# Vector-engine preparation schedule in chunk 0: where the gate/up coefficients are computed, and the order of the down-weight butterflies and splits

A Trainium2 kernel in raw Bass, reviewed for correctness before it was run.

## The reference

~~~python
import numpy as np
import jax
import jax.numpy as jnp
def _softmax(x, axis=-1):
    return jax.nn.softmax(x, axis=axis)
def _gelu(x):
    return jax.nn.gelu(x, approximate=True)
def _silu(x):
    return jax.nn.silu(x)
def _sigmoid(x):
    return jax.nn.sigmoid(x)
def _layernorm(x, axis=-1, eps=1e-05):
    m = jnp.mean(x, axis=axis, keepdims=True)
    v = jnp.var(x, axis=axis, keepdims=True)
    return (x - m) / jnp.sqrt(v + eps)
def _scatter_add(tgt, idx, src, axis=0):
    return tgt.at[idx].add(src)
def _segment_sum(src, seg, n):
    return jax.ops.segment_sum(src, seg, n)
kernel_name = 'mk_recurrent_d1_jaxref_r4_6749d9'
def setup_inputs(seed: int=0):
    np.random.seed(seed)
    _w = jnp.asarray
    def _L0_attn_setup():
        import jax, jax.numpy as jnp
        import numpy as np
        D_MODEL = 512
        N_HEADS = 16
        HEAD_DIM = D_MODEL // N_HEADS
        SCALE = HEAD_DIM ** (-0.5)
        key = jax.random.key(seed)
        ks = jax.random.split(key, 9)
        B, L, D = (4, 1024, D_MODEL)
        s = 1.0 / np.sqrt(D)
        inp = {'x': jax.random.normal(ks[0], (B, L, D), dtype=jnp.float32)}
        inp['Wq'] = jax.random.normal(ks[1], (D, D), dtype=jnp.float32) * s
        inp['bq'] = jnp.zeros((D,), dtype=jnp.float32)
        inp['Wk'] = jax.random.normal(ks[2], (D, D), dtype=jnp.float32) * s
        inp['bk'] = jnp.zeros((D,), dtype=jnp.float32)
        inp['Wv'] = jax.random.normal(ks[3], (D, D), dtype=jnp.float32) * s
        inp['bv'] = jnp.zeros((D,), dtype=jnp.float32)
        inp['Wo'] = jax.random.normal(ks[4], (D, D), dtype=jnp.float32) * s
        inp['bo'] = jnp.zeros((D,), dtype=jnp.float32)
        return inp
    _L0_attn_in = _L0_attn_setup()
    def _L0_ffn_setup():
        import jax, jax.numpy as jnp
        import numpy as np
        HIDDEN = 512
        INTER = 2048
        SCALE = 64.0
        def fwht(x):
            orig_shape = x.shape
            n = orig_shape[-1]
            x = x.reshape(-1, n)
            h = 1
            while h < n:
                x = x.reshape(-1, n // (2 * h), 2, h)
                a, b = (x[:, :, 0, :], x[:, :, 1, :])
                x = jnp.stack([a + b, a - b], axis=2).reshape(-1, n)
                h *= 2
            return (x / jnp.sqrt(jnp.asarray(n, x.dtype))).reshape(orig_shape)
        key = jax.random.key(seed)
        ks = jax.random.split(key, 8)
        inp = jax.random.normal(ks[0], (4, 512, HIDDEN), dtype=jnp.float32)
        SU_ug = jnp.where(jax.random.bernoulli(ks[1], 0.5, (HIDDEN,)), 1.0, -1.0).astype(jnp.float32)
        SU_dp = jnp.where(jax.random.bernoulli(ks[2], 0.5, (INTER,)), 1.0, -1.0).astype(jnp.float32)
        Wscale_ug = jax.random.uniform(ks[3], (2 * INTER,), jnp.float32, 0.5, 1.5)
        Wscale_dp = jax.random.uniform(ks[4], (HIDDEN,), jnp.float32, 0.5, 1.5)
        W_up = jax.random.normal(ks[5], (INTER, HIDDEN), dtype=jnp.float32) * 0.02
        W_gate = jax.random.normal(ks[6], (INTER, HIDDEN), dtype=jnp.float32) * 0.02
        W_down = jax.random.normal(ks[7], (HIDDEN, INTER), dtype=jnp.float32) * 0.02
        return {'input': inp, 'SU_ug': SU_ug, 'SU_dp': SU_dp, 'Wscale_ug': Wscale_ug, 'Wscale_dp': Wscale_dp, 'W_up': W_up, 'W_gate': W_gate, 'W_down': W_down}
    _L0_ffn_in = _L0_ffn_setup()
    _d = {'L0_attn_x': _L0_attn_in['x'], 'L0_attn_Wq': _L0_attn_in['Wq'], 'L0_attn_bq': _L0_attn_in['bq'], 'L0_attn_Wk': _L0_attn_in['Wk'], 'L0_attn_bk': _L0_attn_in['bk'], 'L0_attn_Wv': _L0_attn_in['Wv'], 'L0_attn_bv': _L0_attn_in['bv'], 'L0_attn_Wo': _L0_attn_in['Wo'], 'L0_attn_bo': _L0_attn_in['bo'], 'L0_ffn_SU_ug': _L0_ffn_in['SU_ug'], 'L0_ffn_SU_dp': _L0_ffn_in['SU_dp'], 'L0_ffn_Wscale_ug': _L0_ffn_in['Wscale_ug'], 'L0_ffn_Wscale_dp': _L0_ffn_in['Wscale_dp'], 'L0_ffn_W_up': _L0_ffn_in['W_up'], 'L0_ffn_W_gate': _L0_ffn_in['W_gate'], 'L0_ffn_W_down': _L0_ffn_in['W_down']}
    _x0 = _d['L0_attn_x']
    _d['L0_attn_x'] = jax.random.normal(jax.random.fold_in(jax.random.key(seed), 1), (8, 512, 512), dtype=_x0.dtype)
    del _x0
    return _d
def reference(L0_attn_x, L0_attn_Wq, L0_attn_bq, L0_attn_Wk, L0_attn_bk, L0_attn_Wv, L0_attn_bv, L0_attn_Wo, L0_attn_bo, L0_ffn_SU_ug, L0_ffn_SU_dp, L0_ffn_Wscale_ug, L0_ffn_Wscale_dp, L0_ffn_W_up, L0_ffn_W_gate, L0_ffn_W_down):
    def _L0_attn_ref(x, Wq, bq, Wk, bk, Wv, bv, Wo, bo):
        import jax, jax.numpy as jnp
        import numpy as np
        D_MODEL = 512
        N_HEADS = 16
        HEAD_DIM = D_MODEL // N_HEADS
        SCALE = HEAD_DIM ** (-0.5)
        B, L, D = x.shape
        H, Hd = (N_HEADS, HEAD_DIM)
        q = jnp.einsum('bld,ed->ble', x, Wq) + bq
        k = jnp.einsum('bld,ed->ble', x, Wk) + bk
        v = jnp.einsum('bld,ed->ble', x, Wv) + bv
        phi_q = jax.nn.elu(q) + 1.0
        phi_k = jax.nn.elu(k) + 1.0
        phi_q = phi_q.reshape(B, L, H, Hd)
        phi_k = phi_k.reshape(B, L, H, Hd)
        v = v.reshape(B, L, H, Hd)
        kv_sum = jnp.cumsum(phi_k * v, axis=1)
        context = (phi_q * kv_sum).reshape(B, L, D) * SCALE
        return jnp.einsum('bld,ed->ble', context, Wo) + bo
    def _L0_ffn_ref(input, SU_ug, SU_dp, Wscale_ug, Wscale_dp, W_up, W_gate, W_down):
        import jax, jax.numpy as jnp
        import numpy as np
        HIDDEN = 512
        INTER = 2048
        SCALE = 64.0
        def fwht(x):
            orig_shape = x.shape
            n = orig_shape[-1]
            x = x.reshape(-1, n)
            h = 1
            while h < n:
                x = x.reshape(-1, n // (2 * h), 2, h)
                a, b = (x[:, :, 0, :], x[:, :, 1, :])
                x = jnp.stack([a + b, a - b], axis=2).reshape(-1, n)
                h *= 2
            return (x / jnp.sqrt(jnp.asarray(n, x.dtype))).reshape(orig_shape)
        n = SU_ug.shape[0]
        x = input.reshape(-1, n)
        x = fwht(x * SU_ug) / SCALE
        x_up = x @ W_up.T * (Wscale_ug[:INTER] * SCALE)
        x_gate = x @ W_gate.T * (Wscale_ug[INTER:] * SCALE)
        x = jax.nn.silu(x_gate) * x_up
        x = fwht(x * SU_dp) / SCALE
        x = x @ W_down.T * (Wscale_dp * SCALE)
        return x.reshape(input.shape)
    x = L0_attn_x
    xn = _layernorm(x, axis=-1)
    s = _L0_attn_ref(xn, L0_attn_Wq, L0_attn_bq, L0_attn_Wk, L0_attn_bk, L0_attn_Wv, L0_attn_bv, L0_attn_Wo, L0_attn_bo)
    g = _silu(_L0_ffn_ref(xn, L0_ffn_SU_ug, L0_ffn_SU_dp, L0_ffn_Wscale_ug, L0_ffn_Wscale_dp, L0_ffn_W_up, L0_ffn_W_gate, L0_ffn_W_down))
    x = x + s * g
    return x
_drawn_inputs = setup_inputs
def setup_inputs(seed=0):
    import zlib
    import numpy as np
    out = dict(_drawn_inputs(seed))
    spreads = {'L0_attn_bq': (0.0, 0.305),
     'L0_attn_bk': (0.0, 0.281),
     'L0_attn_bv': (0.0, 0.1),
     'L0_attn_bo': (0.0, 0.8)}
    factors = {}
    for name, (base, spread) in spreads.items():
        noise = np.random.default_rng([zlib.crc32(name.encode()), seed]).standard_normal(out[name].shape)
        drawn = base * np.exp(spread * noise) if base else spread * noise
        out[name] = jnp.asarray(drawn.astype(out[name].dtype))
    for name, factor in factors.items():
        out[name] = (out[name] * factor).astype(out[name].dtype)
    return out
~~~

## The kernel before

This version passed the check below.

Parts that the change does not touch are left out, as marked.

~~~python
from contextlib import ExitStack
import concourse.bass as bass
from concourse import mybir
F32 = mybir.dt.float32
F16 = mybir.dt.float16
BF16 = mybir.dt.bfloat16
I32 = mybir.dt.int32
ALU = mybir.AluOpType
ACT = mybir.ActivationFunctionType
AX_X = mybir.AxisListType.X
REDUCE_MAX = bass.bass_isa.ReduceOp.max
P = 128
CHUNKS, T, D = 8, 512, 512
F = 2048
HEAD_DIM = D // 16
KB = D // P
TB = T // P
NI = F // P
BLOCKS = F // 512
EPS = 1e-5
X_SCALE = 1024.0
TOP = 14
TINY = 27
TINY_ROOT = 77
TINY_SQUARE = 2.0 ** -100
EXPONENT = 0x7F800000
BK, BV, BQ, SU_UG, SU_DP, WS_GATE, WS_UP = 0, 4, 8, 12, 16, 32, 48
VECS = 64
K, V, Q, O = range(4)
SQUARED = (K, Q, O)
M_SU, M_GATE, M_UP, M_DOWN, M_COEF = range(4, 9)
MAXIMA = 9
GATE, UP = 0, 1
UNITS = [(b, m) for b in range(BLOCKS) for m in (GATE, UP)]
GROUPS = NI // KB
EARLY = 2
AHEAD = EARLY * KB
MARGIN = 1.02
HI, LO = 0, 1
def build(nc, x, wk_t, wv_t, wq_t, wo_t, gate_t, up_t, down_t, vecs, rows, ident_in, hada_in, out):
    with ExitStack() as ctx:
        def sb(name, shape, dt=F32):
            return ctx.enter_context(nc.sbuf_tensor(name, shape, dt))
        def sem(name):
            return ctx.enter_context(nc.semaphore(name))
# ... lines 46 to 72 left out
        raw_attn = [ctx_f[:, :, :],
                    ctx_s[:, :, :, :].rearrange("p s k n -> p (s k n)").bitcast(F32)
                    .rearrange("p (k n) -> p k n", k=KB),
                    x_res[:, :, :], x_res[:, :, :]]
        vec = sb("vec", [P, VECS])
        row = sb("row", [P, 2, D])
        bo_row, ws_dp_row = row[:, 0, :], row[:, 1, :]
        ident = sb("ident", [P, P])
        hada = sb("hada", [P, P])
        amax = sb("amax", [P, MAXIMA])
        amax_all = sb("amax_all", [P, MAXIMA])
        norms = sb("norms", [P, 2 * NI])
        down_sums = sb("down_sums", [P, GROUPS])
        half = sb("half", [P, 2 * NI])
        ones = sb("ones", [P, 1], BF16)
        pw = sb("pw", [P, NI])
        s_attn, i_attn = sb("s_attn", [P, 4]), sb("i_attn", [P, 4])
        s_ug, i_ug = sb("s_ug", [P, 2]), sb("i_ug", [P, 2])
        coef_ug = sb("coef_ug", [P, 2, KB])
        bound = sb("bound", [P, NI])
        s_h, i_h = sb("s_h", [P, NI]), sb("i_h", [P, NI])
# ... lines 94 to 104 left out
        ring = [ctx.enter_context(nc.psum_tensor(f"ring{i}", [P, 512], F32)) for i in range(4)]
        down_ps = [ctx.enter_context(nc.psum_tensor(f"down{i}", [P, 512], F32)) for i in range(TB)]
# ... lines 107 to 119 left out
        pool_passed, dve_passed = sem("pool_passed"), sem("dve_passed")
        max_ready, max_all_ready = sem("max_ready"), sem("max_all_ready")
        attn_bounded, pool_step = sem("attn_bounded"), sem("pool_step")
        attn_hi, attn_split = sem("attn_hi"), sem("attn_split")
        flown = sem("flown")
        hada_done, ffn_hi, ffn_split = sem("hada_done"), sem("ffn_hi"), sem("ffn_split")
        coef_ready = sem("coef_ready")
        var_ready, rstd_ready = sem("var_ready"), sem("rstd_ready")
        xn_ready, xp_done, xt_hi, xt_ready = sem("xn_ready"), sem("xp_done"), sem("xt_hi"), sem("xt_ready")
# ... lines 129 to 145 left out
        DOWN_AT = part_at(EARLY - 1, UP) + KB
# ... lines 147 to 149 left out
        def _(sp):
# ... lines 151 to 164 left out
            load_attn(K, wk_t)
            sp.dma_start(vec[:, :], vecs).then_inc(consts_loaded, 16)
            load_attn(V, wv_t)
            load_attn(Q, wq_t)
# ... lines 169 to 193 left out
        def _(pool):
# ... lines 195 to 205 left out
            def weight_max(n, a, b):
                pool.wait_ge(max_ready, n + 1)
                pool.partition_all_reduce(amax_all[:, a:b], amax[:, a:b], P, REDUCE_MAX) \
                    .then_inc(max_all_ready, 1)
            def attn_bound(m):
                n = SQUARED.index(m) + 1
                pool.wait_ge(attn_squared, n)
                pool.partition_all_reduce(amax_all[:, m:m + 1], amax[:, m:m + 1], P, REDUCE_MAX) \
                    .then_inc(pool_step, 1)
                pool.wait_ge(pool_step, n)
                pool.tensor_tensor(amax_all[:, m:m + 1], amax_all[:, m:m + 1], half[:, 0:1], ALU.pow) \
                    .then_inc(attn_bounded, 1)
            rstd_of(0)
            attn_bound(K)
            weight_max(0, V, V + 1)
            attn_bound(Q)
            weight_max(1, M_SU, M_SU + 1)
            pool.wait_ge(norms_read, 1)
            pool.tensor_tensor(norms[:, :], norms[:, :], half[:, :], ALU.pow).then_inc(norms_ready, 1)
            weight_max(2, M_GATE, M_UP + 1)
            weight_max(3, M_COEF, M_COEF + 1)
            weight_max(4, M_DOWN, M_DOWN + 1)
            pool.wait_ge(max_all_ready, 5)
            pool.tensor_tensor(amax_all[:, M_DOWN:M_DOWN + 1], amax_all[:, M_DOWN:M_DOWN + 1], half[:, 0:1],
                               ALU.pow).then_inc(down_bounded, 1)
            ctx_max_of(0)
# ... lines 232 to 238 left out
        def _(act):
# ... lines 240 to 265 left out
            def evict_qkv(c):
                for f in range(KB):
                    for j, m in enumerate((K, V, Q)):
# ... lines 269 to 277 left out
                        if m == V:
                            if not (isinstance(c, int) and c == 0 and f == 0):
                                act.wait_ge(v_used, 4 * c + f)
                            act.activation(v_sb[:, :], bank[:, :], ACT.Identity,
                                           bias=vec[:, BV + f:BV + f + 1], scale=unscale).then_inc(v_evicted, 1)
                            continue
                        e, r, b, done = (e_k, r_k, BK, k_evicted) if m == K else (e_q, r_q, BQ, q_evicted)
                        if not (isinstance(c, int) and c == 0 and f == 0):
                            act.wait_ge(ctx_made, 4 * c + f)
                        act.activation(e[:, :], bank[:, :], ACT.Exp, bias=vec[:, b + f:b + f + 1], scale=unscale)
                        act.activation(r[:, :], bank[:, :], ACT.Relu, bias=vec[:, b + f:b + f + 1],
                                       scale=unscale).then_inc(done, 1)
            def split_part(b, m):
                for k in range(KB):
# ... lines 292 to 294 left out
                    act.activation(ug[:, m, b, k, HI, :], bank[:, :], ACT.Copy,
                                   scale=coef_ug[:, m, k:k + 1]).then_inc(ffn_hi, 1)
            def silu_gates(c):
                first = isinstance(c, int) and c == 0
                for i in range(NI):
                    if first and i in (1, 2):
                        split_part(1, i - 1)
                    if first and i == 6:
                        act.wait_ge(coef_ready, 6)
                        split_down(0)
                    if first and i == 7:
# ... lines 306 to 308 left out
                    if first and i == AHEAD:
                        split_part(2, GATE)
                        split_part(2, UP)
                    act.wait_ge(gate_done, 16 * c + i + 1)
                    if not (isinstance(c, int) and c == 0 and i < 2):
# ... lines 314 to 320 left out
                    if first and i == 12:
                        act.wait_ge(coef_ready, 7)
                        split_attn(O)
            def silu_outs(c):
# ... lines 325 to 334 left out
            for m in (K, V, Q):
                act.wait_ge(coef_ready, m + 1)
                split_attn(m)
                if m == K:
                    square_attn(Q)
            act.wait_ge(consts_loaded, 48)
            evict_qkv(0)
            act.wait_ge(coef_ready, 4)
            split_part(0, GATE)
            split_part(0, UP)
            act.wait_ge(coef_ready, 5)
            silu_gates(0)
            xt_high(1)
# ... lines 348 to 357 left out
        def _(dve):
            class Chain:
                def __init__(self, counter, base):
                    self.counter, self.base, self.n = counter, base, 0
                def after(self, ins):
                    self.n += 1
                    ins.then_inc(self.counter, 1)
                    dve.wait_ge(self.counter, self.base + self.n)
            prep = Chain(prep_step, 0)
            def pow2(chain, src, factor, scale, inverse, least=TINY):
                t = pw[:, 0:src.free_size()]
                chain.after(dve.tensor_scalar(t, src, factor, None, ALU.mult))
                chain.after(dve.tensor_scalar(t.bitcast(I32), t.bitcast(I32), EXPONENT, None, ALU.bitwise_and))
                chain.after(dve.tensor_scalar(inverse.bitcast(I32), t.bitcast(I32), float(least << 23),
                                              -float(TOP << 23), ALU.max, ALU.add))
                chain.after(dve.tensor_scalar(scale.bitcast(I32), inverse.bitcast(I32), -1.0,
                                              float(254 << 23), ALU.mult, ALU.add))
            def absmax(dst, src):
# ... lines 376 to 378 left out
            def ln_stats(c, chain):
                if not (isinstance(c, int) and c == 0):
                    dve.wait_ge(x_ln_loaded, 16 * c)
                for t in range(TB):
                    if isinstance(c, int) and c == 0:
                        dve.wait_ge(x_first_loaded[t], 16)
                    last = dve.bn_stats(stats[:, t, :], x_ln[:, t, :])
                chain.after(last)
                dve.sem_inc(dve_passed, 1)
                for t in range(TB):
                    last = dve.bn_aggr(mean_var[:, t, :], stats[:, t, :])
                chain.after(last)
                dve.tensor_scalar(var_eps[:, :], mean_var[:, :, 1], EPS, None, ALU.add).then_inc(var_ready, 1)
            def ln_scale(c, chain):
                dve.wait_ge(rstd_ready, c + 1)
                chain.after(dve.tensor_scalar(rstd[:, :], rstd[:, :], X_SCALE, None, ALU.mult))
            def normalise(t):
                dve.tensor_scalar(x_ln[:, t, :], x_ln[:, t, :], mean_var[:, t, 0:1], rstd[:, t:t + 1],
# ... lines 397 to 402 left out
            def attention(c, chain, between=()):
                for f in range(KB):
                    if 0 < f <= len(between):
                        between[f - 1]()
                    dve.wait_ge(k_evicted, 4 * c + f + 1)
                    chain.after(dve.scalar_tensor_tensor(e_k[:, :], e_k[:, :], 1.0, r_k[:, :], ALU.min, ALU.add))
                    dve.wait_ge(v_evicted, 4 * c + f + 1)
                    dve.tensor_tensor(e_k[:, :], e_k[:, :], v_sb[:, :], ALU.mult).then_inc(v_used, 1)
                    dve.wait_ge(v_used, 4 * c + f + 1)
                    dve.tensor_tensor_scan(r_k[:, :], e_k[:, :], e_k[:, :], 0.0, ALU.add, ALU.bypass)
                    dve.wait_ge(q_evicted, 4 * c + f + 1)
                    chain.after(dve.scalar_tensor_tensor(e_q[:, :], e_q[:, :], 1.0, r_q[:, :], ALU.min, ALU.add))
                    dve.tensor_tensor(ctx_f[:, f, :], e_q[:, :], r_k[:, :], ALU.mult).then_inc(ctx_made, 1)
                    if not between:
# ... lines 417 to 419 left out
            def ctx_absmax(c, f, chain):
                dve.wait_ge(ctx_made, 4 * c + f + 1)
                chain.after(absmax(ctx_max[:, f:f + 1], ctx_f[:, f, :]))
            def ctx_absmax_all(chain):
                dve.tensor_reduce(ctx_max[:, KB:KB + 1], ctx_max[:, 0:KB], AX_X, ALU.max).then_inc(ctx_max_ready, 1)
            def ctx_scale(c, chain):
                dve.wait_ge(ctx_max_all_ready, c + 1)
                pow2(chain, ctx_max_all[:, 0:1], 1.0, s_c[:, :], i_c[:, :])
                if not (isinstance(c, int) and c == 0):
                    take_back_o(chain)
            def take_back_o(chain):
                chain.after(dve.tensor_scalar(o_out[:, :], i_c[:, :], i_attn[:, O:O + 1], HEAD_DIM ** -0.5,
                                              ALU.mult, ALU.mult))
            def split_ctx(f, chain):
                chain.after(dve.tensor_scalar(ctx_s[:, HI, f, :], ctx_f[:, f, :], s_c[:, 0:1], None, ALU.mult))
                dve.scalar_tensor_tensor(ctx_s[:, LO, f, :], ctx_f[:, f, :], s_c[:, 0:1], ctx_s[:, HI, f, :],
                                         ALU.mult, ALU.subtract).then_inc(ctx_split, 1)
            def hidden(c, i, chain):
# ... lines 438 to 445 left out
                if not (isinstance(c, int) and c == 0 and i < KB + 2):
                    dve.wait_ge(down_step, 16 * c + i - 1)
                chain.after(dve.tensor_copy(h[:, HI, :], h_f))
                dve.tensor_tensor(h[:, LO, :], h_f, h[:, HI, :], ALU.subtract).then_inc(h_ready, 1)
            def gate_argument(c, t):
# ... lines 451 to 454 left out
            def outputs(c, chain):
                gate_argument(c, 0)
                gate_argument(c, 1)
                for t in range(TB):
# ... lines 459 to 461 left out
                    dve.scalar_tensor_tensor(s_f, ring[t][:, :], o_out[:, 0:1], bo_row, ALU.mult, ALU.add) \
                        .then_inc(o_read, 1)
                    dve.wait_ge(o_read, 4 * c + t + 1)
                    dve.wait_ge(gate_ready, 4 * c + t + 1)
                    chain.after(dve.tensor_tensor(s_f, s_f, gate_g[:, t % 2, :], ALU.mult))
                    if t + 2 < TB:
                        gate_argument(c, t + 2)
                    if t == 0:
                        dve.wait_ge(x_res_loaded, 16 * c + 16)
                    dve.tensor_tensor(x_res[:, t, :], x_res[:, t, :], s_f, ALU.add).then_inc(out_ready, 1)
            def feed_forward(c, chain, last):
                for i in range(NI):
                    hidden(c, i, chain)
                    if i == 1:
                        ctx_scale(c, chain)
                    if 2 <= i < 2 + KB:
                        split_ctx(i - 2, chain)
                    if not last and i == 6:
                        ln_stats(c + 1, chain)
                    if not last and i == 8:
                        ln_scale(c + 1, chain)
                    if not last and 9 <= i < 9 + TB:
                        normalise(i - 9)
                if not last:
                    xt_low(c + 1)
                outputs(c, chain)
            def first_feed_forward(chain):
                for i in range(AHEAD, NI):
                    hidden(0, i, chain)
                    if i % 4 in (1, 2) and i // 4 < BLOCKS - 1:
                        split_part(i // 4 + 1, i % 4 - 1)
                    if i == 10:
                        ctx_scale(0, chain)
                    if i == 10:
                        ln_stats(1, chain)
                    if i == 11:
                        prepare_o()
                        ln_scale(1, chain)
                    if 11 <= i < 11 + KB:
                        split_ctx(i - 11, chain)
                    if i == 12:
                        split_attn(O)
                    if i >= 12:
                        normalise(i - 12)
                xt_low(1)
                outputs(0, chain)
            def weight_scale(m):
                if m == V:
                    dve.wait_ge(max_all_ready, 1)
                else:
                    dve.wait_ge(attn_bounded, SQUARED.index(m) + 1)
                pow2(prep, amax_all[:, m:m + 1], MARGIN, s_attn[:, m:m + 1], i_attn[:, m:m + 1], TINY_ROOT)
                dve.tensor_scalar(i_attn[:, m:m + 1], i_attn[:, m:m + 1], 1.0 if m == O else 1.0 / X_SCALE,
                                  None, ALU.mult).then_inc(coef_ready, 1)
            def split_attn(m):
                for k in range(KB):
                    dve.wait_ge(attn_hi, 4 * m + k + 1)
                    dve.scalar_tensor_tensor(w_attn[:, m, LO, k, :], raw_attn[m][:, k, :], s_attn[:, m:m + 1],
                                             w_attn[:, m, HI, k, :], ALU.mult, ALU.subtract).then_inc(attn_split, 1)
            def prepare_o():
                weight_scale(O)
                dve.wait_ge(coef_ready, 7)
                take_back_o(prep)
            def butterfly(src, dst, half):
                a = src.rearrange("p (a two b) n -> p a two b n", two=2, b=half)
                d = dst.rearrange("p (a two b) n -> p a two b n", two=2, b=half)
                dve.tensor_tensor(d[:, :, 0], a[:, :, 0], a[:, :, 1], ALU.add)
                return dve.tensor_tensor(d[:, :, 1], a[:, :, 0], a[:, :, 1], ALU.subtract)
            fly_rows = fly.rearrange("p (k n) -> p k n", k=KB)
            fly_cols = fly.rearrange("p (k n) -> p k n", k=NI)
            def fly_columns(g):
                cols = down_raw[:, :, g * P:(g + 1) * P]
                prep.after(butterfly(cols, fly_cols, 4))
                prep.after(butterfly(fly_cols, cols, 8))
            def fly_four(raw, done):
                if done:
                    dve.wait_ge(flown, done)
                prep.after(butterfly(raw, fly_rows, 1))
                butterfly(fly_rows, raw, 2).then_inc(flown, 1)
            def fly_part(b, m):
                fly_four(ug_raw[:, m, b, :, :], part_at(b, m) // KB)
            def fly_down(g):
                fly_four(down_raw[:, KB * g:KB * g + KB, :], 2 * EARLY + g)
            def split_down(g):
                for k in range(KB * g, KB * g + KB):
                    dve.wait_ge(ffn_hi, DOWN_AT + k + 1)
                    dve.scalar_tensor_tensor(down[:, k, LO, :], early_bank(DOWN_AT + k)[:, :], coef_down[:, k:k + 1],
                                             down[:, k, HI, :], ALU.mult, ALU.subtract).then_inc(ffn_split, 1)
            def split_part(b, m):
                for k in range(KB):
                    n = part_at(b, m) + k
                    dve.wait_ge(ffn_hi, n + 1)
                    bank = early_bank(n) if b < EARLY else ring[k]
                    dve.scalar_tensor_tensor(ug[:, m, b, k, LO, :], bank[:, :], coef_ug[:, m, k:k + 1],
                                             ug[:, m, b, k, HI, :], ALU.mult, ALU.subtract).then_inc(ffn_split, 1)
            dve.memset(ones[:, :], 1.0).then_inc(ones_set, 1)
            ln_stats(0, prep)
            ln_scale(0, prep)
            for t in range(TB):
                normalise(t)
            dve.wait_ge(attn_raw_loaded[V], 16)
            absmax(amax[:, V:V + 1], flat_attn(V)).then_inc(max_ready, 1)
            weight_scale(K)
            xt_low(0)
            weight_scale(V)
            split_attn(K)
            split_attn(V)
            weight_scale(Q)
            split_attn(Q)
            dve.wait_ge(consts_loaded, 48)
            absmax(amax[:, M_SU:M_SU + 1], vec[:, SU_UG:SU_UG + KB]).then_inc(max_ready, 1)
            def columns(g):
                if g == 0:
                    dve.wait_ge(down_squared, GROUPS)
                    dve.wait_ge(flown, 2 * EARLY)
                fly_columns(g)
            def part(b, m):
                dve.wait_ge(squared, 2 * b + m + 1)
                fly_part(b, m)
            def read_norms():
                dve.wait_ge(normed, len(UNITS))
                dve.tensor_scalar(norms[:, :], down_ps[0][:, 0:2 * NI], MARGIN, TINY_SQUARE, ALU.mult, ALU.max) \
                    .then_inc(norms_read, 1)
            chain = Chain(dve_step, 0)
            def third():
                read_norms()
                part(1, UP)
                dve.wait_ge(norms_ready, 1)
                dve.tensor_reduce(amax[:, M_GATE:M_UP + 1], norms[:, :].rearrange("p (m i) -> p m i", m=2),
                                  AX_X, ALU.max).then_inc(max_ready, 1)
            part(0, GATE)
            attention(0, chain, (lambda: part(0, UP), lambda: part(1, GATE), third))
            dve.wait_ge(max_all_ready, 3)
            prep.after(dve.tensor_scalar(pw[:, 2:4], amax_all[:, M_GATE:M_UP + 1], amax_all[:, M_SU:M_SU + 1],
                                         None, ALU.mult))
            pow2(prep, pw[:, 2:4], D ** 0.5, s_ug[:, :], i_ug[:, :])
            prep.after(dve.tensor_scalar(coef_ug[:, GATE, :], vec[:, SU_UG:SU_UG + KB], s_ug[:, GATE:GATE + 1],
                                         None, ALU.mult))
            dve.tensor_scalar(coef_ug[:, UP, :], vec[:, SU_UG:SU_UG + KB], s_ug[:, UP:UP + 1], None, ALU.mult) \
                .then_inc(coef_ready, 1)
            dve.wait_ge(coef_ready, 4)
            split_part(0, GATE)
            prep.after(dve.tensor_tensor(su2[:, :], amax_all[:, M_SU:M_SU + 1], amax_all[:, M_SU:M_SU + 1], ALU.mult))
            prep.after(dve.tensor_tensor(bound[:, :], vec[:, WS_GATE:WS_GATE + NI], vec[:, WS_UP:WS_UP + NI], ALU.mult))
            prep.after(dve.tensor_scalar(bound[:, :], bound[:, :], su2[:, 0:1], float(D), ALU.mult, ALU.mult))
            prep.after(dve.tensor_tensor(bound[:, :], bound[:, :], norms[:, 0:NI], ALU.mult))
            prep.after(dve.tensor_tensor(bound[:, :], bound[:, :], norms[:, NI:2 * NI], ALU.mult))
            pow2(prep, bound[:, :], 1.0, s_h[:, :], i_h[:, :])
            split_part(0, UP)
            for m, dst, w in ((GATE, gate_out, WS_GATE), (UP, up_out, WS_UP)):
                prep.after(dve.tensor_scalar(dst[:, :], vec[:, w:w + NI], i_ug[:, m:m + 1],
                                             D ** -0.5 / X_SCALE, ALU.mult, ALU.mult))
            dve.tensor_tensor(up_out[:, :], up_out[:, :], s_h[:, :], ALU.mult).then_inc(coef_ready, 1)
            prep.after(dve.tensor_tensor(coef_down[:, :], vec[:, SU_DP:SU_DP + NI], i_h[:, :], ALU.mult))
            absmax(amax[:, M_COEF:M_COEF + 1], coef_down[:, :]).then_inc(max_ready, 1)
            columns(0)
            prep.after(dve.tensor_reduce(amax[:, M_DOWN:M_DOWN + 1], down_sums[:, :], AX_X, ALU.add))
            dve.tensor_scalar(amax[:, M_DOWN:M_DOWN + 1], amax[:, M_DOWN:M_DOWN + 1], MARGIN, TINY_SQUARE,
                              ALU.mult, ALU.max).then_inc(max_ready, 1)
            dve.wait_ge(coef_ready, 5)
            hidden(0, 0, chain)
            split_part(1, GATE)
            columns(1)
            hidden(0, 1, chain)
            split_part(1, UP)
            dve.wait_ge(max_all_ready, 4)
            dve.wait_ge(down_bounded, 1)
            prep.after(dve.tensor_tensor(pw[:, 4:5], amax_all[:, M_COEF:M_COEF + 1],
                                         amax_all[:, M_DOWN:M_DOWN + 1], ALU.mult))
            pow2(prep, pw[:, 4:5], (F * P) ** 0.5, s_d[:, :], i_d[:, :])
            prep.after(dve.tensor_scalar(coef_down[:, :], coef_down[:, :], s_d[:, 0:1], None, ALU.mult))
            dve.tensor_scalar(i_d[:, :], i_d[:, :], F ** -0.5, None, ALU.mult).then_inc(coef_ready, 1)
            columns(2)
            hidden(0, 2, chain)
            columns(3)
            hidden(0, 3, chain)
            fly_down(0)
            hidden(0, 4, chain)
            hidden(0, 5, chain)
            split_down(0)
            fly_down(1)
            split_down(1)
            fly_down(2)
            fly_down(3)
            fly_part(2, GATE)
            hidden(0, 6, chain)
            split_down(2)
            split_down(3)
            fly_part(2, UP)
            hidden(0, 7, chain)
            split_part(2, GATE)
            fly_part(3, GATE)
            split_part(2, UP)
            fly_part(3, UP)
            for f in range(KB):
                ctx_absmax(0, f, chain)
            ctx_absmax_all(chain)
            first_feed_forward(chain)
            before = chain.n
            steps = before + 1
            with dve.Fori(1, CHUNKS - 1) as c:
                chain = Chain(dve_step, c * steps - (steps - before))
                attention(c, chain)
                feed_forward(c, chain, False)
                assert chain.n == steps
            chain = Chain(dve_step, (CHUNKS - 1) * steps - (steps - before))
            attention(CHUNKS - 1, chain)
            feed_forward(CHUNKS - 1, chain, True)
        @block.tensor
        def _(pe):
            def product(bank, pairs):
                for n, (lhs, rhs) in enumerate(pairs):
                    mm = pe.matmul(bank[:, :], lhs, rhs, start=(n == 0), stop=(n == len(pairs) - 1))
                return mm
            def transposes(c):
                pe.wait_ge(xn_ready, 4 * c + 4)
                for k in range(KB):
                    if not (isinstance(c, int) and c == 0):
                        if k % 2 == 0:
                            pe.wait_ge(silu_ready, 16 * c - 1 + k // 2)
                        else:
                            pe.wait_ge(up_read, 16 * c - 1 + k // 2)
                    for t in range(TB):
                        mm = pe.transpose(ring[k][:, t * P:(t + 1) * P], x_ln[:, t, k * P:(k + 1) * P], ident[:, :])
                    mm.then_inc(xp_done, 1)
            def norm(u):
                b, m = UNITS[u]
                at = m * NI + 4 * b
                pe.wait_ge(squared, u + 1)
                for n in range(4):
                    for k in range(KB):
                        mm = pe.matmul(down_ps[0][:, at + n:at + n + 1], squares[:, u % 2, k, n * P:(n + 1) * P],
                                       ones[:, :], start=(k == 0), stop=(k == KB - 1))
                mm.then_inc(normed, 1)
            def qkv(c, units=()):
                units = list(units)
                if not (isinstance(c, int) and c == 0):
                    pe.wait_ge(xt_ready, 4 * c + 4)
                for f in range(KB):
                    for j, m in enumerate((K, V, Q)):
                        n = 3 * f + j
                        if n < 4:
                            if not (isinstance(c, int) and c == 0):
                                pe.wait_ge(o_read, 4 * c - 4 + n + 1)
                        else:
                            before = (n - 4) // 3
                            pe.wait_ge((k_evicted, v_evicted, q_evicted)[(n - 4) % 3], 4 * c + before + 1)
                        cols = slice(f * P, (f + 1) * P)
                        for k in range(KB):
                            if isinstance(c, int) and c == 0 and f == 0:
                                if m == K:
                                    pe.wait_ge(xt_ready, k + 1)
                                pe.wait_ge(attn_split, 4 * m + k + 1)
                            w_hi, w_lo = w_attn[:, m, HI, k, cols], w_attn[:, m, LO, k, cols]
                            pe.matmul(ring[n % 4][:, :], w_hi, xt[:, HI, k, :], start=(k == 0), stop=False)
                            pe.matmul(ring[n % 4][:, :], w_hi, xt[:, LO, k, :], start=False, stop=False)
                            mm = pe.matmul(ring[n % 4][:, :], w_lo, xt[:, HI, k, :], start=False, stop=(k == KB - 1))
                        mm.then_inc(qkv_done, 1)
                        if n >= 1 and units:
                            norm(units.pop(0))
                for u in units:
                    norm(u)
            def gate_or_up(c, i, m):
                n = 2 * i + m
                first = isinstance(c, int) and c == 0
                b = i // 4
                if first and i in (0, KB):
                    pe.wait_ge(ffn_split, part_at(b, m) + KB)
                if first and i == AHEAD - 1:
                    pe.wait_ge(ffn_split, DOWN_AT + NI - KB + 2 + m + 1)
                elif first and i == AHEAD + 1:
                    pe.wait_ge(ffn_split, part_at(b, UP) + 2 + m + 1)
                elif first and i >= AHEAD and i % 4 == 0:
                    pe.wait_ge(ffn_split, part_at(b, UP) + (KB if m == UP else 1))
                elif first and i >= AHEAD and i % 4 == 2 and b < BLOCKS - 1:
                    pe.wait_ge(ffn_split, part_at(b + 1, GATE) + m + 1)
                elif first and i >= AHEAD and i % 4 == 3 and b < BLOCKS - 1:
                    pe.wait_ge(ffn_split, part_at(b + 1, UP) + 2 + m + 1)
                elif n < 4:
                    pe.wait_ge((k_evicted, v_evicted, q_evicted)[(8 + n) % 3], 4 * c + (8 + n) // 3 + 1)
                else:
                    pe.wait_ge(silu_ready if m == GATE else up_read, 16 * c + i - 1)
                cols = slice(i % 4 * P, (i % 4 + 1) * P)
                pairs = []
                for k in range(KB):
                    w_hi, w_lo = ug[:, m, i // 4, k, HI, cols], ug[:, m, i // 4, k, LO, cols]
                    pairs += [(w_hi, xt[:, HI, k, :]), (w_hi, xt[:, LO, k, :]), (w_lo, xt[:, HI, k, :])]
                product(ring[(12 + n) % 4], pairs).then_inc(gate_done if m == GATE else up_done, 1)
            def down_product(c, i):
                if i == 0:
                    if isinstance(c, int) and c == 0:
                        pe.wait_ge(ffn_split, DOWN_AT + NI // 2)
                    else:
                        pe.wait_ge(gate_ready, 4 * c)
                if isinstance(c, int) and c == 0 and i >= NI // 2 and i % 4 == 0:
                    pe.wait_ge(ffn_split, DOWN_AT + i + KB)
                pe.wait_ge(h_ready, 16 * c + i + 1)
                h = h_slot(c, i)
                for t in range(TB):
                    cols = slice(t * P, (t + 1) * P)
                    pairs = ((h[:, HI, cols], down[:, i, HI, :]), (h[:, HI, cols], down[:, i, LO, :]),
                             (h[:, LO, cols], down[:, i, HI, :]))
                    for n, (lhs, rhs) in enumerate(pairs):
                        mm = pe.matmul(down_ps[t][:, :], lhs, rhs, start=(i == 0 and n == 0),
                                       stop=(i == NI - 1 and n == 2))
                mm.then_inc(down_step, 1)
            def out_product(c, last):
                pe.wait_ge(ctx_split, 4 * c + 4)
                if isinstance(c, int) and c == 0:
                    pe.wait_ge(attn_split, 16)
                for t in range(TB):
# ... lines 773 to 792 left out
            def hadamard(b, m):
# ... lines 794 to 797 left out
                for k in range(KB):
                    if m == UP and (b == EARLY or k >= 2):
                        pe.wait_ge(ffn_split, part_at(b, GATE) + k + 1)
                    elif b == EARLY and k < 2:
                        pe.wait_ge(ffn_split, DOWN_AT + NI - KB + k + 1)
                    elif b == EARLY:
                        pe.wait_ge((silu_ready, up_read)[k % 2], AHEAD)
                    else:
                        pe.wait_ge((silu_ready, up_read)[k % 2], 4 * (b - 1) + (2 if m == UP else k // 2) + 1)
                    pe.matmul(ring[k][:, :], hada[:, :], ug_raw[:, m, b, k, :], start=True, stop=True) \
                        .then_inc(hada_done, 1)
# ... lines 809 to 820 left out
            def feed_forward(c, last):
                for i in range(NI):
                    gate_or_up(c, i, GATE)
                    gate_or_up(c, i, UP)
                    if i >= 1:
                        down_product(c, i - 1)
# ... lines 827 to 830 left out
            def first_feed_forward():
                for i in range(AHEAD - 1):
                    gate_or_up(0, i, GATE)
                    gate_or_up(0, i, UP)
                    if i in (0, 1):
                        hadamard(1, i)
# ... lines 837 to 843 left out
                down_product(0, 6)
                gate_or_up(0, 7, GATE)
                gate_or_up(0, 7, UP)
                hadamard(2, GATE)
                down_product(0, 7)
                hadamard(2, UP)
                for i in range(AHEAD, NI):
                    gate_or_up(0, i, GATE)
                    gate_or_up(0, i, UP)
                    if i > AHEAD:
                        down_product(0, i - 1)
# ... lines 855 to 864 left out
            pe.wait_ge(norms_read, 1)
            hadamard(0, GATE)
            hadamard(0, UP)
            first_feed_forward()
            with pe.Fori(1, CHUNKS - 1) as c:
# ... lines 870 to 873 left out
def kernel(**inputs):
# ... lines 875 to 899 left out
    args = [nc.dram_tensor(k, v.shape, mybir.dt.from_np(v.dtype), kind="ExternalInput").ap()
            for k, v in arrays.items()]
    args.append(nc.dram_tensor("out", (CHUNKS, T, D), F32, kind="ExternalOutput").ap())
# ... lines 903 to 906 left out
~~~

## The change

The change shortens the serial stretch on the vector engine in the first chunk. The gate/up power-of-two scales and `coef_ug` are now computed inside `third()`, as soon as Pool has reduced the norms, so ScalarE can start `split_part(0, GATE)` right after its last qkv eviction rather than after the whole of `attention(0, ...)`. In the down-weight preparation, `fly_down(1)` moves ahead of `split_down(0)`. The second group's butterflies then run while ScalarE is still making the first group's high halves, and TensorE finds its next Hadamard input ready.

~~~diff
--- before.py
+++ after.py
@@ -588,19 +588,19 @@
                 part(1, UP)
                 dve.wait_ge(norms_ready, 1)
                 dve.tensor_reduce(amax[:, M_GATE:M_UP + 1], norms[:, :].rearrange("p (m i) -> p m i", m=2),
                                   AX_X, ALU.max).then_inc(max_ready, 1)
+                dve.wait_ge(max_all_ready, 3)
+                prep.after(dve.tensor_scalar(pw[:, 2:4], amax_all[:, M_GATE:M_UP + 1], amax_all[:, M_SU:M_SU + 1],
+                                             None, ALU.mult))
+                pow2(prep, pw[:, 2:4], D ** 0.5, s_ug[:, :], i_ug[:, :])
+                prep.after(dve.tensor_scalar(coef_ug[:, GATE, :], vec[:, SU_UG:SU_UG + KB], s_ug[:, GATE:GATE + 1],
+                                             None, ALU.mult))
+                dve.tensor_scalar(coef_ug[:, UP, :], vec[:, SU_UG:SU_UG + KB], s_ug[:, UP:UP + 1], None, ALU.mult) \
+                    .then_inc(coef_ready, 1)
+                dve.wait_ge(coef_ready, 4)
             part(0, GATE)
             attention(0, chain, (lambda: part(0, UP), lambda: part(1, GATE), third))
-            dve.wait_ge(max_all_ready, 3)
-            prep.after(dve.tensor_scalar(pw[:, 2:4], amax_all[:, M_GATE:M_UP + 1], amax_all[:, M_SU:M_SU + 1],
-                                         None, ALU.mult))
-            pow2(prep, pw[:, 2:4], D ** 0.5, s_ug[:, :], i_ug[:, :])
-            prep.after(dve.tensor_scalar(coef_ug[:, GATE, :], vec[:, SU_UG:SU_UG + KB], s_ug[:, GATE:GATE + 1],
-                                         None, ALU.mult))
-            dve.tensor_scalar(coef_ug[:, UP, :], vec[:, SU_UG:SU_UG + KB], s_ug[:, UP:UP + 1], None, ALU.mult) \
-                .then_inc(coef_ready, 1)
-            dve.wait_ge(coef_ready, 4)
             split_part(0, GATE)
             prep.after(dve.tensor_tensor(su2[:, :], amax_all[:, M_SU:M_SU + 1], amax_all[:, M_SU:M_SU + 1], ALU.mult))
             prep.after(dve.tensor_tensor(bound[:, :], vec[:, WS_GATE:WS_GATE + NI], vec[:, WS_UP:WS_UP + NI], ALU.mult))
             prep.after(dve.tensor_scalar(bound[:, :], bound[:, :], su2[:, 0:1], float(D), ALU.mult, ALU.mult))
@@ -637,10 +637,10 @@
             hidden(0, 3, chain)
             fly_down(0)
             hidden(0, 4, chain)
             hidden(0, 5, chain)
+            fly_down(1)
             split_down(0)
-            fly_down(1)
             split_down(1)
             fly_down(2)
             fly_down(3)
             fly_part(2, GATE)
~~~

## The check

The check is the build for the chip, then a run in the instruction-level simulator with its race detector on. The run must end, and the outputs must be finite and agree with the reference within bounds. The ways it can end:

A. it passes
B. a data race: two accesses to the same memory (SBUF, PSUM or DRAM) that nothing orders, a PSUM bank conflict among them
C. a semaphore race: a wait that different increments can meet, or an increment or clear that is not ordered with a wait and can change what the wait sees
D. deadlock or hang: instructions wait on each other for ever, whether the build finds the cycle, the simulator stops, or the run times out
E. NaN or inf turns up in an output or on the way
F. wrong values: finite, but they differ from the reference by more than the check allows
G. a read of memory that was never written or still holds another tile's data, or an access out of bounds
H. the build refuses the kernel: no space, an operand or instruction that the hardware rules do not allow, or a check of the builder such as low-precision accumulation
I. the chip stops the program with an error

## The review, before the run

**New wait inside attention (deadlock).** `third()` runs before the f=3 trip and now waits `max_all_ready >= 3`.
- That value comes from Pool's `weight_max(2, M_GATE, M_UP + 1)`, which needs `max_ready >= 3`.
- The `max_ready` increments are V (1), M_SU (2) and the `tensor_reduce` just above the new wait (3).
- Everything Pool does before that point had to finish for `norms_ready`, which `third()` already waited on. Between the two Pool only runs `weight_max(2)`, so there is no cycle.
- ScalarE and TensorE are at f=3 of qkv. ScalarE's `act.wait_ge(ctx_made, 4 * c + f)` needs 3, which the f=0..2 trips supply. They can wait for the vector engine, but it waits for neither at the new place.

**`coef_ready` counts.** K, V and Q give 1 to 3, the moved instruction gives 4, `up_out` 5, `i_d` 6 and `weight_scale(O)` 7. The order is unchanged and all increments come from one engine, so `dve.wait_ge(coef_ready, 4)` has one meaning.

**Ordering lost by the earlier increment.** Before, `coef_ready >= 4` implied that the vector engine had issued all of attention; now it does not.
- ScalarE behind this wait runs only `split_part(0, GATE)` and `split_part(0, UP)`, then waits for 5. The fifth increment still follows attention and both vector splits.
- Those splits read `early_bank(n)` and `coef_ug` and write `ug[..., HI, :]`. Attention f=3 uses `e_k`, `r_k`, `v_sb`, `e_q`, `r_q` and `ctx_f`, so the visible code has no overlap.
- The norms bank `down_ps[0]` is protected by TensorE's `pe.wait_ge(norms_read, 1)` before `hadamard(0, GATE)`.

**Scratch and same-engine hazards.** `pw[:, 2:4]` is the source and `pw[:, 0:2]` is `pow2`'s scratch, so they are disjoint. Each step goes through `prep.after`, and the last `coef_ug` write is waited through `coef_ready`. The later `pow2` on `bound` overwrites all 16 columns only after those waits. `split_part(0, GATE)` and the `su2` step inherit both waits from `third()`, which always runs, because `between` has three entries and f reaches 3. The moved code uses `prep`, not `chain`, so `before`, `steps` and the assert keep their numbers.

**`fly_down(1)` before `split_down(0)`.**
- `fly_down(0)` waits `flown >= 4` and raises it to 5. `fly_down(1)` waits 5 and raises it to 6. Groups 2 and 3 wait 6 and 7. The sequence is the same.
- `fly` is not overwritten before its last reader is done, since each `fly_four` waits for the previous `flown`.
- `fly_down(1)` touches only `fly` and `down_raw[:, 4:8]`. `split_down(0)` touches `down[:, 0:4]` and PSUM. Even if `down` lies over `down_raw` row by row, these rows differ.
- All column butterflies finish earlier through `prep.after`. The moved call waits only on vector-engine progress, so it cannot block `split_down(0)`.

**PSUM bank reuse: the least trusted place.** `flown >= 6` used to imply that `split_down(0)` had finished; now it does not. If TensorE's Hadamard for down group 1 relied on that to reuse the four early banks, it would overwrite a bank still being read.
- That function is left out. The early banks appear to be `down_ps`, reused every four products.
- `hadamard(0, UP)` already needs an explicit `ffn_split` wait, because `part(0, UP)` flies long before `split_part(0, GATE)`.
- The visible code waits explicitly per bank: `pe.wait_ge(ffn_split, part_at(b, GATE) + k + 1)` and `DOWN_AT + NI - KB + k + 1`.
- A shared rule of "wait for the split four products back" would cover group 1: n = 20..23 would wait for 17..20. That is probable but not shown.

**Numerics, shapes and build.** The instructions, operands and constants are identical and only their position changes. No new read precedes its write.

Chances: A 90%, B 5%, C 1%, D 2%, E 0.3%, F 1%, G 0.3%, H 0.3%, I 0.1%.

Forecast: A

## The result

The version passed the check.

## Which parts matter

Each of these was run through the same check:

- the change without its part at lines 592 to 602 (from `part(0, GATE)`) of the kernel before: passed the check
- the change without its part at lines 641 to 642 (from `split_down(0)`) of the kernel before: passed the check

## Why

The whole change and each of its two moves alone passed, so neither move needs the other. What follows says what keeps each one safe.

**The new wait cannot close a cycle.** On the vector engine, in `third()`, the `tensor_reduce` with `.then_inc(max_ready, 1)` stands first and `dve.wait_ge(max_all_ready, 3)` follows it. In Pool's code, `weight_max(2, M_GATE, M_UP + 1)` waits `max_ready >= 3`. The increments before it are V, M_SU and this `tensor_reduce`, three in all. `dve.wait_ge(norms_ready, 1)` shows that Pool has already passed everything up to its norms `pow`, so only that one reduction remains. Had the block been put above the `tensor_reduce`, the vector engine would have waited for a third `max_all_ready` while Pool waited for a third `max_ready` from a later vector instruction: a hang (not run).

**ScalarE and TensorE are not starved into the loop.** `third()` runs as `between[2]`, before trip f=3. Trips f=0..2 have given `ctx_made` 3, which is what ScalarE's `act.wait_ge(ctx_made, 4 * c + f)` asks at f=3. Pool's path to the third reduction takes nothing from f=3.

**The counters keep their meaning.** The moved block still gives the fourth `coef_ready`, after K, V and Q and before `up_out`. It uses `prep`, so `chain.n`, and with it `before` and `steps`, stay as they were. Had it used `chain`, six more steps would have entered `before`, and `assert chain.n == steps` would have stopped the build (not run).

**The earlier fourth increment gives ScalarE little new freedom.** After `act.wait_ge(coef_ready, 4)` it runs `split_part(0, GATE)` and `split_part(0, UP)`, then stops at `act.wait_ge(coef_ready, 5)`. The fifth increment still follows all of `attention(0, ...)` and both vector splits. In the code shown, the two ScalarE splits and trip f=3 share no buffer. The norms columns in `down_ps[0]` are read before `norms_read`, on which TensorE waits before `hadamard(0, GATE)`.

**The butterfly order is intact.** `fly_four` waits on `flown`: `fly_down(0)` on 4, `fly_down(1)` on 5, then 6 and 7. These values come from earlier vector butterflies only, so `fly_down(1)` cannot block `split_down(0)`. Had `fly_down(2)` been moved ahead of `fly_down(1)`, it would have waited for 6 with `flown` at 5, and the sixth increment behind it: a hang (not run).

**Bank reuse for down group 1.** `flown >= 6` no longer implies that `split_down(0)` is done. `DOWN_AT` is `part_at(EARLY - 1, UP) + KB`, the end of the fourth part, so 16: group 0 is products 16..19 and group 1 is 20..23. `down_product(0, 0)` waits `ffn_split >= DOWN_AT + NI // 2`, 24, before it writes `down_ps`. This suggests that both groups pass through `down_ps`, so group 1 would need splits 17..20 first. The wait that provides this is not printed. The race detector found nothing with this move alone or with both, so, if the two groups do share banks, something other than `flown` orders them in the simulated run.

The evidence does not settle which line that is, nor whether the left-out allocations alias any buffer of trip f=3 with `ug`. It also shows no timing, so any gain in speed is not run.

## On a chip

No run on a chip is shown, and nothing shown tells whether either move saves time there. The PSUM page of the Trainium skill says that ScalarE and VectorE touching one bank and quadrant at once raises an error on the chip, even for two reads. `split_down` and `split_part` keep ScalarE and VectorE apart through `ffn_hi`, while the waits that keep TensorE off those banks for down group 1 are in lines left out.

## The review in hindsight

The forecast was right. The deciding step was counting `max_ready` to three and seeing that `norms_ready` had already carried Pool to just before `weight_max(2, M_GATE, M_UP + 1)`; that rules out a deadlock at the new wait.

The bank argument has a real flaw. It says that the early banks "appear to be `down_ps`, reused every four products", and the per-bank waits it then cites guard writes to `ring[k]`. The printed code shows that the last down group lies elsewhere. `gate_or_up` at `i == AHEAD - 1` writes `ring[2]` and `ring[3]` and waits `DOWN_AT + NI - KB + 2 + m + 1`, the splits of products 30 and 31. Those products must therefore have been in the ring.

For groups 0 and 1 the better evidence was `pe.wait_ge(ffn_split, DOWN_AT + NI // 2)` ahead of the first write of `down_product`. The review did mark the place as the least trusted and the rule as not shown, so the flaw did not change the result.

## What to carry to other kernels

When a block with a wait moves earlier on one engine, list what the producer of that semaphore still has to do and check that none of it comes from code now behind the wait. When a signalling instruction moves ahead of other work on its engine, its semaphore stops vouching for that work: find every waiter that relied on it, here possibly the reuse of PSUM banks after `flown`, and look for a wait of its own. Keep moved steps on the same step counter, so that loop bases computed from the other counter stay true.
